# A change to a kernel

A Trainium2 kernel in raw Bass. Each change is traced through the code before it is run; then its result is given, and at the end why.

## The inputs

The reference program's inputs, by name, type and shape:

~~~text
L0_attn_a_x: float32 [16, 512, 256]
L0_attn_a_Wq: float32 [256, 256]
L0_attn_a_bq: float32 [256]
L0_attn_a_Wk: float32 [256, 256]
L0_attn_a_bk: float32 [256]
L0_attn_a_Wv: float32 [256, 256]
L0_attn_a_bv: float32 [256]
L0_attn_a_Wo: float32 [256, 256]
L0_attn_a_bo: float32 [256]
L0_attn_b_Wqkv: float32 [256, 768]
L0_attn_b_Wout: float32 [256, 256]
L0_attn_b_bout: float32 [256]
L0_ffn_w_gate: int32 [768, 256]
L0_ffn_w_up: int32 [768, 256]
L0_ffn_w_down: int32 [256, 768]
~~~

## The kernel

This version passes the check below. Parts that the changes do not touch are left out, as marked.

~~~python
import numpy as np
import concourse.bass as bass
from concourse import mybir
from concourse.alu_op_type import AluOpType as ALU
from contextlib import ExitStack
F32, F32R = mybir.dt.float32, mybir.dt.float32r
F16, BF16, I32 = mybir.dt.float16, mybir.dt.bfloat16, mybir.dt.int32
ACT = mybir.ActivationFunctionType
AX = mybir.AxisListType
SEQS, S, D = 16, 512, 256
HEADS, DH = 16, 16
HID = 768
P = 128
NT, KT, FT = S // P, D // P, HID // P
GROUPS = 4
PAIRS = HEADS // 2
PACK = HEADS // 2 * S + HEADS * S
HALF, GLOBALS = 32, 4
MASKED = -1e30
EPS = 1e-5
SM_SCALE = float(DH) ** -0.5
DEQUANT = float(np.float32(1.0 / 127.0))
EXACT = 2048.0
WINDOW = [(max(t * P - HALF, 0), min((t + 1) * P + HALF, S)) for t in range(NT)]
WINDOW[0] = (0, P + HALF + GLOBALS)
WIDE = [b - a + (GLOBALS if t else 0) for t, (a, b) in enumerate(WINDOW)]
UNITS_A = [[]] + [[(c, 0, 0), (c, 3, WIDE[0])] for c in range(4)] + [[(c, 1, 0), (c, 2, WIDE[1])] for c in range(4)]
UNITS_B = [[(c, 0, 0)] for c in range(4)] + [[(c, 1, 0), (c, 3, 3 * P)] for c in range(4)] + \
          [[(c, 2, 0), (c + 1, 2, 2 * P)] for c in (0, 2)]
WIDTH_A = [S] + [WIDE[0] + WIDE[3]] * 4 + [WIDE[1] + WIDE[2]] * 4
NU = {"A": len(UNITS_A), "B": len(UNITS_B)}
BATCHES = {"A": [(0,), (1, 2, 3, 4), (5, 6, 7, 8)], "B": [(0, 1, 2, 3), (4, 5, 6, 7), (8, 9)]}
LAGS = {"A": (4, 2, 2), "B": (2, 2, 2)}
BATCH_OF = {k: [b for b, units in enumerate(BATCHES[k]) for _ in units] for k in NU}
RING = 6
UNITS = {k: GROUPS * NU[k] for k in NU}
USES = GROUPS * 3
DEN_UNITS = HEADS * NT
SETDMA = 12 * 16
GU = {"OA": 2 + GROUPS, "OB": GROUPS, "F": 2 * FT, "PA": 4, "PB": 8, "VA": 0, "VB": 0}
DU = {"OA": 3, "OB": 2, "F": KT + 2, "PA": KT, "PB": KT, "VA": 1, "VB": 1}
LINKS = {"OA": 0, "OB": 1, "F": 4, "PA": 4, "PB": 4, "VA": 0, "VB": 0}
TICKS = 80
FIRST = {"A": 40, "B": 40}
def places(sums, o, norm, ffn, norm2, proj, v):
    at = [(k, n, sums[n]) for n in range(2) for k in ("S", "S1", "S2")]
    for n in range(GROUPS + 2):
        at += [("O", n, o[0] + o[1] * n), ("O1", n, o[0] + o[1] * n + 1), ("O2", n, o[0] + o[1] * n + 2)]
    for n, (first, turned) in enumerate((norm, norm2)):
        at += [(f"N{i}", n, first + d) for i, d in enumerate((0, 1, 3, 4, 5, 6))] + [("X", n, turned), ("X1", n, turned + 1)]
    for f in range(FT):
        at += [(k, f, ffn[0] + ffn[1] * f + d) for k, d in (("G", 0), ("U", 1), ("H", 2), ("I", 3), ("J", 4), ("D", ffn[2]))]
    for n in range(4):
        at += [(k, n, proj[0] + proj[1] * n + d) for k, d in (("T", 0), ("T1", 1), ("T2", 2), ("W", proj[2]), ("W1", proj[2] + 1), ("W2", proj[2] + 3))]
    at += [("V", 0, v[0]), ("V1", 0, v[1])]
    return sorted(at, key=lambda place: place[2])
PLACES = {"A": places(sums=(78, -1), o=(-1, 2), norm=(11, 19), ffn=(23, 3, 6), norm2=(45, 53), proj=(57, 4, 4), v=(12, 14)),
          "B": places(sums=(78, -1), o=(-1, 2), norm=(11, 19), ffn=(21, 3, 6), norm2=(43, 51), proj=(53, 5, 4), v=(12, 14))}
class Count:
    def __init__(self, const, per=0):
        self.const, self.per = const, per
    def __add__(self, k):
        return Count(self.const + k.const, self.per + k.per) if isinstance(k, Count) else Count(self.const + k, self.per)
    def __mul__(self, k):
        return Count(self.const * k, self.per * k)
    def at(self, turn):
        return self.const + self.per * turn if isinstance(turn, int) or not self.per else turn * self.per + self.const
class Block:
    def __init__(self, name, seq, parity, before):
        self.name, self.seq, self.parity = name, seq, parity
        total = lambda w: sum((before[k] * w[k] for k in before), Count(0))
        self.gu, self.d, self.link = total(GU), total(DU), total(LINKS)
        self.ln = before["F"] + before["PA"] + before["PB"]
        self.o = before["OA"] + before["OB"]
        self.f = before["F"]
        self.p = before["PA"] + before["PB"]
        self.pb = before["PB"]
class Slot:
    def __init__(self, att, blocks, before):
        self.att, self.blocks, self.early = att, {}, None
        for name, seq, parity in blocks:
            self.blocks[name] = Block(name, seq, parity, dict(before))
            before[name] = before[name] + 1
        b = self.blocks
        self.out = b.get("OA") or b.get("OB")
        self.ffn = b.get("F")
        self.proj = b.get("PA") or b.get("PB")
        self.v = b.get("VA") or b.get("VB")
        self.high_by_act = att is None or att[0] == "A"
    def steps(self, tick):
        for kind, n, at in PLACES[self.att[0] if self.att else "A"]:
            if kind[0] in "SO":
                block = self.early if kind[0] == "S" and n == 0 else self.out
            elif kind[0] == "V":
                block = self.v
            elif kind in "GUHIJD" or kind[0] in "NX" and n == 0:
                block = self.ffn
            else:
                block = self.proj
            if at == tick and block is not None and not (kind[0] == "W" and block.name == "PA"):
                yield kind, n, block
def schedule():
    c = Count
    before = {k: c(0) for k in GU}
    first = [Slot(None, [("PA", c(0), 0)], before), Slot(("A", c(0), 0, None), [("VA", c(0), 0), ("PA", c(1), 1)], before)]
    ev, od, ev2, od2 = c(0, 2), c(1, 2), c(2, 2), c(3, 2)
    def counts():
        return {"OA": c(0, 2), "OB": c(0, 2), "F": c(0, 4), "PB": c(0, 2), "PA": c(2, 2), "VA": c(1, 2), "VB": c(0, 2)}
    def turn(last):
        n = counts()
        return [
            Slot(("A", od, 1, ("A", ev)), [("OA", ev, 0), ("VA", od, 1), ("F", ev, 0), ("PB", ev, 0)], n),
            Slot(("B", ev, 0, ("A", od)), [("OA", od, 1), ("VB", ev, 0), ("F", od, 1), ("PB", od, 1)], n),
            Slot(("B", od, 1, ("B", ev)), [("OB", ev, 0), ("VB", od, 1), ("F", ev, 0)] + [("PA", ev2, 0)] * (not last), n),
            Slot(None if last else ("A", ev2, 0, ("B", od)),
                 [("OB", od, 1)] + [("VA", ev2, 0)] * (not last) + [("F", od, 1)] + [("PA", od2, 1)] * (not last), n),
        ]
    body, tail = turn(False), turn(True)
    for slots in (body, tail):
        for s, after in zip(slots, slots[1:]):
            s.early = after.out
    first[-1].early = body[0].out
    body[-1].early = Block("OA", ev2, 0, {k: c(v.const + v.per, v.per) for k, v in counts().items()})
    return first, body, tail
def pass_at(s, tick):
    first, tick = FIRST[s.att[0] if s.att else "A"], max(tick, 0)
    return (False, tick, first) if tick < first else (True, tick - first, TICKS - first)
def units_at(u, ticks, count):
    return range(u * count // ticks, (u + 1) * count // ticks)
def batches_due(kind, u):
    for j in range(GROUPS):
        for b, units in enumerate(BATCHES[kind]):
            if min(j * NU[kind] + units[-1] + LAGS[kind][b], UNITS[kind]) == u:
                yield j, b
def out_first(block):
    return GU[block.name] - GROUPS
def spread(ap, n):
    return bass.AP(tensor=ap.tensor, offset=ap.offset, ap=[list(x) for x in ap.ap] + [[0, n]])
def build(nc, x_in, Wq, bq, Wk, bk, Wv, bv, Wo, bo, Wqkv, Wout, bout, w_gate, w_up, w_down,
          cos_in, sin_in, masks_in, eye_in, sel_in, swap_in, strip_in, out):
    nc.disable_value_cache = True
    first, body, tail = schedule()
    ctx = ExitStack()
    with ctx:
        def sb(name, shape, dt):
            return ctx.enter_context(nc.sbuf_tensor(name, shape, dt))
        def sem(name):
            return ctx.enter_context(nc.semaphore(name))
# ... lines 149 to 155 left out
        w_u = sb("w_u", [P, KT, HID], F32R)
        w_d = sb("w_d", [P, FT, D], F32R)
        cos = sb("cos", [P, S], F32)
        sin = sb("sin", [P, S], F32)
# ... lines 160 to 199 left out
        o_sb = sb("o_sb", [P, GROUPS, S], F32)
        tmp = sb("tmp", [P, 4, S], F32)
        h = [sb(f"h{i}", [P, 2, S], F32R) for i in range(2)]
        s_bank = [ctx.enter_context(nc.psum_tensor(f"s_bank{i}", [P, S], F32)) for i in range(3)]
        o_bank = ctx.enter_context(nc.psum_tensor("o_bank", [P, S], F32))
        gu_bank = [ctx.enter_context(nc.psum_tensor(f"gu_bank{i}", [P, S], F32)) for i in range(2)]
        d_bank = ctx.enter_context(nc.psum_tensor("d_bank", [P, NT, D], F32))
        def d_half(i):
            return d_bank[:, 2 * i:2 * i + 2, :].rearrange("p a b -> p (a b)")
        def q_pack(b):
            return pack[:, b, 0:PAIRS * S].rearrange("p (n s) -> p n s", s=S)
        def k_pack(b):
            return pack[:, b, PAIRS * S:PACK].rearrange("p (n s) -> p n s", s=S)
        BUFFER = {("A", 0): 1, ("A", 1): 0, ("U", 0): 1, ("U", 1): 1, ("R", 0): 0, ("R", 1): 0}
# ... lines 214 to 246 left out
        gu_ready = sem("gu_ready")
        gu_taken = sem("gu_taken")
# ... lines 249 to 258 left out
        on_high = sem("on_high")
        on_ready = sem("on_ready")
        on_used = sem("on_used")
        tanh_ready = sem("tanh_ready")
        h_high = sem("h_high")
        h_ready = sem("h_ready")
        h_used = sem("h_used")
# ... lines 266 to 270 left out
        at = [0]
        def stage(*shape):
            n = int(np.prod(shape))
            a = st[:, at[0]:at[0] + n]
            at[0] += n
            names = "abc"[:len(shape)]
            return a.rearrange(f"p ({' '.join(names)}) -> p {' '.join(names)}", **dict(zip(names, shape)))
# ... lines 278 to 290 left out
        NW, NC = 12, 16
        block = ctx.enter_context(nc.Block())
        @block.sync
        def _(sp):
# ... lines 295 to 321 left out
            def load_q(kind, parity):
                rotated, qp = int(kind == "R"), q_pack(BUFFER[kind, parity])
                for j in range(GROUPS):
                    for n in range(4):
                        sp.dma_start(qp[32 * n:32 * n + 32, 2 * j:2 * j + 2, :], src[32 * j:32 * j + 32, rotated, 0, n // 2, :, :])\
                            .then_inc(packed[kind, parity, j], 16)
            def load_k(kind, parity):
                rotated, kp = int(kind == "R"), k_pack(BUFFER[kind, parity])
                for j in range(GROUPS):
                    for n in range(4):
                        for e in range(2):
                            r = slice(32 * j + DH * e, 32 * j + DH * e + DH)
                            sp.dma_start(kp[32 * n + DH * e:32 * n + DH * e + DH, 4 * j + e:4 * j + e + 3:2, :],
                                         src[r, rotated, 1, n % 2, :, :]).then_inc(packed[kind, parity, j], 16)
            def slot(s, turn):
                if s.proj and s.proj.name == "PA":
                    if s.proj.seq.const:
                        sp.wait_ge(biased, s.proj.p.at(turn))
                    sp.dma_start(x_next[:, :, :],
                                 x_in[bass.ds(s.proj.seq.at(turn), 1)].rearrange("a (t p) n -> p (a t) n", p=P))\
                        .then_inc(x_landed, 16)
                if s.v and s.v.name == "VA":
                    seq, parity = s.v.seq, s.v.parity
                    if not seq.per:
                        sp.wait_ge(filled, 1)
                    sp.wait_ge(d_taken, (s.v.d + 1).at(turn))
                    if seq.const:
                        sp.wait_ge(a_used, (seq * USES).at(turn))
                    for c in range(4):
                        first_head = 8 * (c // 2) + c % 2
                        sp.dma_start(v_glob[32 * c:32 * c + GLOBALS, c::4, :],
                                     v_aug[parity][0:GLOBALS, 0, first_head:first_head + 7:2, :]).then_inc(v_glob_in, 16)
                if s.att and s.att[0] == "B":
                    _, seq, parity, _ = s.att
                    sp.wait_ge(rot_ready, (seq * 4 + 4).at(turn))
                    if parity == 0:
                        sp.wait_ge(a_scores, ((seq + 2) * UNITS["A"]).at(turn))
                    else:
                        sp.wait_ge(b_scores, (seq * UNITS["B"]).at(turn))
                    load_q("R", parity)
                    load_k("R", parity)
                if s.out and s.out.name == "OB":
                    seq, parity = s.ffn.seq, s.ffn.parity
                    sp.wait_ge(d_taken, (s.ffn.d + DU["F"]).at(turn))
                    sp.dma_start(out[bass.ds(seq.at(turn), 1)].rearrange("a (t p) n -> p (a t) n", p=P),
                                 x[parity][:, :, :]).then_inc(x_stored[parity], 16)
                if s.proj:
                    name, seq, parity = s.proj.name, s.proj.seq, s.proj.parity
                    if name == "PB" and parity == 0:
                        sp.wait_ge(a_scores, ((seq + 1) * UNITS["A"]).at(turn))
                    elif name == "PB":
                        sp.wait_ge(den_scores, (seq * DEN_UNITS).at(turn))
                    elif parity == 0 and seq.per:
                        sp.wait_ge(den_scores, (seq * DEN_UNITS).at(turn))
                    elif seq.per:
                        sp.wait_ge(b_scores, ((seq + -1) * UNITS["B"]).at(turn))
                    else:
                        sp.wait_ge(cleared, parity + 1)
                    kind, per = ("U", 2) if name == "PB" else ("A", 1)
                    sp.wait_ge(gu_taken, (s.proj.gu + (per + 1)).at(turn))
                    load_q(kind, parity)
                    sp.wait_ge(gu_taken, (s.proj.gu + (3 * per + 1)).at(turn))
                    load_k(kind, parity)
            for s in first:
# ... lines 386 to 394 left out
        def _(pe):
# ... lines 396 to 420 left out
            pe.wait_ge(w_taken, 5)
            pe.wait_ge(w_staged, len(banks) - 5)
            pe.wait_ge(w_flag, 1)
            pe.transpose(gu_bank[0][0:1, 0:P], w_top, eye[:, :]).then_inc(w_turned, 1)
# ... lines 425 to 427 left out
            def unit_bank(u):
                return s_bank[u % 3]
            def split_passes(lhs, rhs):
                return ((lhs[0], rhs[0]), (lhs[1], rhs[0]), (lhs[0], rhs[1]))
            def outputs_taken(s, turn, j):
                kind, seq, parity, prev = s.att
                if j:
                    pe.wait_ge(a_out_taken if kind == "A" else b_out_taken, (seq * GROUPS + j).at(turn))
                elif prev:
                    kind, pseq = prev
                    pe.wait_ge(a_out_taken if kind == "A" else b_out_taken, ((pseq + 1) * GROUPS).at(turn))
            def value(parity, j, c, t, n):
                return v_aug[parity][:, t, 8 * (c // 2) + 2 * j + c % 2, 0:n]
# ... lines 441 to 544 left out
            def b_values(s, turn, j, batch):
# ... lines 546 to 554 left out
                last.then_inc(b_used, 1)
            def gu(block, k, turn):
                if (block.gu + (k - 1)).const > 0:
                    pe.wait_ge(gu_taken, (block.gu + (k - 1)).at(turn))
                return gu_bank[k % 2]
            def sums(block, n, turn):
                pe.wait_ge(a_out_taken, (block.seq * GROUPS + 2 * (n + 1)).at(turn))
                if n == 0:
                    pe.wait_ge(d_taken, block.d.at(turn))
                    banks = [d_half(0), d_half(1)]
                else:
                    banks = [gu(block, k, turn)[:, :] for k in range(2)]
                for jj in range(2):
                    for t in range(NT):
                        last = pe.transpose(banks[jj][:, t * P:(t + 1) * P], o_sb[:, 2 * n + jj, t * P:(t + 1) * P], eye[:, :])
                    if n or jj:
                        last.then_inc(gu_ready if n else d_ready, 1)
            def out_step(block, n, turn):
                w = wa_o if block.name == "OA" else wb_o
                if n < GROUPS:
                    bank = gu(block, out_first(block) + n, turn)
                    pe.wait_ge(spread_ready, (block.o * GROUPS + (n + 1)).at(turn))
                    for t in range(NT):
                        last = pe.transpose(bank[:, t * P:(t + 1) * P], tmp[:, n, t * P:(t + 1) * P], eye[:, :])
                    last.then_inc(gu_ready, 1)
                if n >= 2:
                    j = n - 2
                    if j == 0:
                        pe.wait_ge(d_taken, (block.d + (DU[block.name] - 2)).at(turn))
                    pe.wait_ge(on_ready, (block.o * GROUPS + (j + 1)).at(turn))
                    for t in range(NT):
                        for i, (a, b) in enumerate(split_passes(h, w)):
                            last = pe.matmul(d_bank[:, t, :], a[:, j % 2, t * P:(t + 1) * P], b[:, j, :],
                                             start=j == 0 and i == 0 and t % 2 == 0, stop=j == GROUPS - 1 and i == 2,
                                             skip_group_check=True)
                        if j == GROUPS - 1 and t % 2:
                            last.then_inc(d_ready, 1)
                    if j < GROUPS - 1:
                        last.then_inc(on_used, 1)
            def turn_x(block, turn):
                banks = [d_half(k) for k in range(KT)]
                if block.d.const:
                    pe.wait_ge(d_taken, block.d.at(turn))
                for t in range(NT):
                    pe.wait_ge(xn_ready, (block.ln * NT + (t + 1)).at(turn))
                    for k in range(KT):
                        last = pe.transpose(banks[k][:, t * P:(t + 1) * P], xn[:, t, k * P:(k + 1) * P], eye[:, :])
                        if t == NT - 1:
                            last.then_inc(d_ready, 1)
            def plain(a, exact):
                return a if exact else a.bitcast(F32)
            def x_there(block, part, k, turn):
                if part:
                    pe.wait_ge(d_taken, (block.d + (k + 1)).at(turn))
                else:
                    pe.wait_ge(xT_high, (block.ln * KT + (k + 1)).at(turn))
            def ffn_up(block, f, up, part, turn, exact):
                w = w_u if up else w_g
                if part == 0:
                    gu(block, 2 * f + up, turn)
                for k in range(KT):
                    if f == 0 and not up:
                        x_there(block, part, k, turn)
                    last = pe.matmul(gu_bank[up][:, :], plain(w[:, k, f * P:(f + 1) * P], exact), plain(xT[part][:, k, :], exact),
                                     start=k == 0 and part == 0, stop=k == KT - 1 and part == 1)
                if part:
                    last.then_inc(gu_ready, 1)
            def ffn_down(block, f, turn, exact):
                if f == 0:
                    pe.wait_ge(d_taken, (block.d + KT).at(turn))
                pe.wait_ge(h_ready, (block.f * FT + (f + 1)).at(turn))
                for t in range(NT):
                    for i in range(2):
# ... lines 628 to 632 left out
                if f < FT - 1:
                    last.then_inc(h_used, 1)
            def qk_step(block, n, turn):
                pa = block.name == "PA"
                bank = gu(block, n if pa else 2 * n, turn)
                w = wa_qk if pa else wb_qk
                for i, (part, w_part) in enumerate(((0, w[0]), (0, w[1]), (1, w[0]))):
                    for k in range(KT):
                        if n == 0 and i != 1:
                            x_there(block, part, k, turn)
                        last = pe.matmul(bank[:, :], w_part[:, k, n * P:(n + 1) * P], xT[part][:, k, :],
                                         start=k == 0 and i == 0, stop=k == KT - 1 and i == 2)
                last.then_inc(gu_ready, 1)
            def swap_step(block, n, turn):
                pe.wait_ge(gu_taken, (block.gu + (2 * n + 1)).at(turn))
                for i in range(2):
                    last = pe.matmul(gu_bank[1][:, :], swap[:, :], src[:, 0, n // 2, i, n % 2, :], start=i == 0, stop=i == 1)
                last.then_inc(gu_ready, 1)
            def v_step(block, turn):
                w = wa_v if block.name == "VA" else wb_v
# ... lines 653 to 661 left out
            def slot(s, turn, exact):
                values = {"A": a_values, "B": b_values}
                for tick in range(-1, TICKS):
                    second, u, ticks = pass_at(s, tick)
                    if s.att and tick >= 0:
                        kind = s.att[0]
                        if kind == "A" and second and u == 0:
                            turn_maxima(s, turn)
                        count = DEN_UNITS if kind == "B" and not second else UNITS[kind]
                        for i in units_at(u, ticks, count):
                            if kind == "A":
                                a_unit(s, turn, i, second)
                            else:
                                (b_unit if second else den_unit)(s, turn, i)
                            for j, b in batches_due(kind, i) if second else ():
                                values[kind](s, turn, j, b)
                    for kind, n, block in s.steps(tick):
                        if kind == "S" and block.name == "OA":
                            sums(block, n, turn)
                        elif kind == "O":
                            out_step(block, n, turn)
                        elif kind == "X":
                            turn_x(block, turn)
                        elif kind == "G" and n == 0:
                            for up, part in ((0, 0), (1, 0), (0, 1)):
                                ffn_up(block, n, up, part, turn, exact)
                        elif kind in "GU":
                            for part in range(int(kind == "U" and n == 0), 2):
                                ffn_up(block, n, int(kind == "U"), part, turn, exact)
                        elif kind == "D":
                            ffn_down(block, n, turn, exact)
                        elif kind == "T":
                            qk_step(block, n, turn)
                        elif kind == "W":
                            swap_step(block, n, turn)
                        elif kind == "V":
                            v_step(block, turn)
                if s.att:
                    for j, b in batches_due(s.att[0], UNITS[s.att[0]]):
                        values[s.att[0]](s, turn, j, b)
            def slots(exact):
                for s in first:
                    slot(s, 0, exact)
                with pe.Fori(0, SEQS // 2 - 1) as turn:
                    for s in body:
                        slot(s, turn, exact)
                for s in tail:
                    slot(s, SEQS // 2 - 1, exact)
# ... lines 710 to 714 left out
        def _(act):
# ... lines 716 to 729 left out
            def den_exponential(s, turn, u):
                _, seq, parity, _ = s.att
                hh, t = divmod(u, NT)
                act.wait_ge(den_scores, (seq * DEN_UNITS + (u + 1)).at(turn))
                act.activation(probs[:, u % 3, 0:S // 2].bitcast(BF16), s_bank[u % 3][:, :], ACT.Exp, scale=SM_SCALE,
                               accum_out=den[parity][:, hh // 4, t, hh % 4:hh % 4 + 1]).then_inc(den_exp, 1)
            def x_high(block, turn):
                for k in range(KT):
                    act.wait_ge(d_ready, (block.d + (k + 1)).at(turn))
                    act.activation(xT[0][:, k, :], d_half(k), ACT.Copy).then_inc(xT_high, 1)
            def on_high_step(block, n, turn):
                act.wait_ge(gu_taken, (block.gu + (out_first(block) + n + 1)).at(turn))
                if n >= 2:
                    act.wait_ge(on_used, (block.o * (GROUPS - 1) + (n - 1)).at(turn))
                act.activation(h[0][:, n % 2, :], o_sb[:, n, :], ACT.Copy).then_inc(on_high, 1)
            def half_tanh(block, f, turn):
                if f >= 2:
                    act.wait_ge(h_ready, (block.f * FT + (f - 1)).at(turn))
                act.wait_ge(gu_ready, (block.gu + (2 * f + 1)).at(turn))
                act.activation(tmp[:, f % 2, :], gu_bank[0][:, :], ACT.Tanh, scale=0.5 * DEQUANT).then_inc(tanh_ready, 1)
            def high(block, f, turn):
                act.wait_ge(gu_taken, (block.gu + (2 * f + 2)).at(turn))
                if f >= 2:
                    act.wait_ge(h_used, (block.f * (FT - 1) + (f - 1)).at(turn))
                act.activation(h[0][:, f % 2, :], tmp[:, f % 2, :], ACT.Copy).then_inc(h_high, 1)
            def qk_step(block, n, att, turn):
                pa = block.name == "PA"
                k = n if pa else 2 * n
                act.wait_ge(gu_ready, (block.gu + (k + 1)).at(turn))
                dst = src[:, 0, n // 2, 0, n % 2, :]
                if pa:
                    act.activation(dst, gu_bank[k % 2][:, :], ACT.Identity, bias=qk_bias[:, n:n + 1]).then_inc(qk_high, 1)
                else:
                    act.activation(dst, gu_bank[k % 2][:, :], ACT.Copy).then_inc(qk_high, 1)
            def rot_high_step(block, n, att, turn):
                if n == 0 and att[0] == "B":
                    for j in range(GROUPS):
                        act.wait_ge(packed["R", att[2], j], Count(SETDMA, SETDMA).at(turn))
                act.wait_ge(rot_sum, (block.seq * 4 + (n + 1)).at(turn))
                act.activation(src[:, 1, n // 2, 0, n % 2, :], tmp[:, 2 * (n % 2), :], ACT.Copy).then_inc(rot_high, 1)
            def slot(s, turn):
                for tick in range(-1, TICKS):
                    second, u, ticks = pass_at(s, tick)
                    if s.att and second:
                        if s.att[0] == "A" and u == 0:
                            act.wait_ge(ntop_turned, (s.att[1] + 1).at(turn))
                            act.activation(ntopT[:, :], s_bank[0][0:2 * HEADS, :], ACT.Copy).then_inc(ntopT_ready, 1)
                        for i in units_at(u, ticks, UNITS[s.att[0]]):
                            exp(s, turn, i)
                    elif s.att and s.att[0] == "B" and tick >= 0:
                        for d in units_at(u, ticks, DEN_UNITS):
                            den_exponential(s, turn, d)
                    for kind, n, block in s.steps(tick):
                        if kind == "O1" and n < GROUPS and s.high_by_act:
                            on_high_step(block, n, turn)
                        elif kind == "X":
                            x_high(block, turn)
                        elif kind == "U":
                            half_tanh(block, n, turn)
                        elif kind == "J" and s.high_by_act:
                            high(block, n, turn)
                        elif kind == "T1":
                            qk_step(block, n, s.att, turn)
                        elif kind == "W2":
                            rot_high_step(block, n, s.att, turn)
            for n in range(5, 16):
                act.wait_ge(w_turned, n + 1)
                bank = all_banks[n % len(all_banks)]
                if n < 13:
                    dst, k, half = (st_gT, st_uT)[(n - 5) // 4], (n - 5) // 2 % 2, (n - 5) % 2
                    act.activation(dst[:, k, half * 3 * P:(half + 1) * 3 * P], bank[:, 0:3 * P], ACT.Copy).then_inc(w_staged, 1)
                else:
                    f = 2 * (n - 13)
                    act.activation(st_dT[:, f:f + 2, :], bank.rearrange("p (k n) -> p k n", k=2), ACT.Copy).then_inc(w_staged, 1)
            act.wait_ge(c_in, 16 * NC)
            act.wait_ge(w_raw, 48)
            for s in first:
                slot(s, 0)
            with act.Fori(0, SEQS // 2 - 1) as turn:
# ... lines 809 to 813 left out
        def _(dve):
            done = [0]
            def then(ins):
                done[0] += 1
                ins.then_inc(prep, 1)
                dve.wait_ge(prep, done[0])
            def split(parts, a):
                then(dve.tensor_copy(parts[0], a))
                return dve.tensor_tensor(parts[1], a, parts[0].bitcast(F32), ALU.subtract)
            dve.memset(st_ocols, 0.0).then_inc(zeroed, 1)
            dve.memset(st_brows, 0.0).then_inc(zeroed, 1)
# ... lines 825 to 849 left out
            def split_b():
                split([w[:, :, :] for w in wb_qk], st_bqkv[:, :, 0:2 * D])
                split([w[:, :, :] for w in wb_v], st_bqkv[:, :, 2 * D:3 * D])
                split([w[:, :, :] for w in wb_o], st_brows).then_inc(wb_split, 1)
# ... lines 854 to 864 left out
            def minus_maxima(s, turn):
# ... lines 866 to 869 left out
                dve.wait_ge(top_link, (seq * 2 + 1).at(turn))
                dve.tensor_scalar(ntop[:, :, 0:HEADS], top[:, :, :], -1.0, None, ALU.mult).then_inc(top_link, 1)
                dve.wait_ge(top_link, (seq * 2 + 2).at(turn))
                dve.scalar_tensor_tensor(ntop[:, :, HEADS:2 * HEADS], top[:, :, :], -1.0, ntop[:, :, 0:HEADS],
                                         ALU.mult, ALU.subtract).then_inc(ntop_ready, 1)
            def take_out(s, turn, j):
                kind, seq, parity, _ = s.att
                used, taken = (a_used, a_out_taken) if kind == "A" else (b_used, b_out_taken)
                dve.wait_ge(used, (seq * USES + (j + 1) * 3).at(turn))
                dve.tensor_copy(o_sb[:, j, :], o_bank[:, :]).then_inc(taken, 1)
            def linked(block, n, ins, turn):
                ins.then_inc(link, 1)
                dve.wait_ge(link, (block.link + n).at(turn))
            def spread_group(block, j, turn):
                dst = tmp[:, j, :].rearrange("p (a b) -> p a b", b=32)
                if j % 2 == 0 and block.pb.const:
                    dve.wait_ge(rot_ready, (block.pb * 4 + (j // 2 - 1)).at(turn))
                dve.tensor_copy(dst, spread(rden[:, j, :, :].rearrange("p t c -> p (t c)"), 32)).then_inc(spread_ready, 1)
            def reciprocals(block, n, turn):
                if block.name == "OA":
                    for jj in range(2):
                        if n == 0:
                            dve.wait_ge(d_ready, (block.d + 1).at(turn))
                            bank = d_half(jj)
                        else:
                            dve.wait_ge(gu_ready, (block.gu + (jj + 1)).at(turn))
                            bank = gu_bank[jj][:, :]
                        a = bank.rearrange("p (t c r) -> p t c r", c=4, r=2 * DH)[:, :, :, DH]
                        ins = dve.reciprocal(rden[:, 2 * n + jj, :, :], a)
                        if n or jj:
                            ins.then_inc(gu_taken if n else d_taken, 1)
                    if not n:
                        dve.wait_ge(d_taken, (block.d + 1).at(turn))
                    else:
                        dve.wait_ge(gu_taken, (block.gu + 2).at(turn))
                elif n == 0:
                    dve.wait_ge(den_exp, ((block.seq + 1) * DEN_UNITS).at(turn))
                    linked(block, 1, dve.reciprocal(rden[:, :, :, :].rearrange("p j t c -> p (j t c)"),
                                                    den[block.parity][:, :, :, :].rearrange("p j t c -> p (j t c)")), turn)
            def out_step(block, n, turn):
                if n < GROUPS:
                    dve.wait_ge(gu_ready, (block.gu + (out_first(block) + n + 1)).at(turn))
                    dve.tensor_tensor(o_sb[:, n, :], o_sb[:, n, :], gu_bank[n % 2][:, :], ALU.mult).then_inc(gu_taken, 1)
                elif n == GROUPS + 1:
                    dve.wait_ge(biased, block.p.at(turn))
                    for t in (0, 2):
                        xs = x[block.parity][:, t:t + 2, :]
                        dve.wait_ge(d_ready, (block.d + (DU[block.name] - 1 + t // 2)).at(turn))
                        dve.tensor_tensor(xs, xs, d_bank[:, t:t + 2, :], ALU.add).then_inc(d_taken, 1)
            def on_high_step(block, n, turn):
                dve.wait_ge(gu_taken, (block.gu + (out_first(block) + n + 1)).at(turn))
                if n >= 2:
                    dve.wait_ge(on_used, (block.o * (GROUPS - 1) + (n - 1)).at(turn))
                dve.tensor_copy(h[0][:, n % 2, :], o_sb[:, n, :]).then_inc(on_high, 1)
            def on_low_step(block, n, turn):
                dve.wait_ge(on_high, (block.o * GROUPS + (n + 1)).at(turn))
                dve.tensor_tensor(h[1][:, n % 2, :], o_sb[:, n, :], h[0][:, n % 2, :].bitcast(F32), ALU.subtract).then_inc(on_ready, 1)
            def normalise(block, part, last, turn):
                xs = x_next if block.name == "PA" else x[block.parity]
                if part:
                    done = (0, 1, 0, 2, 3, 4)[part]
                    if done:
                        dve.wait_ge(link, (block.link + done).at(turn))
                if part == 0:
                    if block.name == "PA":
                        dve.wait_ge(x_landed, ((block.seq + 1) * 16).at(turn))
                    for t in range(NT):
                        if block.name != "PA" and t % 2 == 0:
                            dve.wait_ge(d_taken, (last.d + (DU[last.name] - 1 + t // 2)).at(turn))
                        ins = dve.bn_stats(stats[:, t, :], xs[:, t, :])
                    ins.then_inc(link, 1)
                elif part == 1:
                    dve.memset(pause[:, :], 0.0)
                    for t in range(NT):
                        ins = dve.bn_aggr(mv[:, t, :], stats[:, t, :])
                    ins.then_inc(mv_ready, 1)
                elif part == 2:
                    dve.wait_ge(root_ready, (block.ln + 1).at(turn))
                    dve.scalar_tensor_tensor(newton[:, :], root[:, :], -0.5, root[:, :], ALU.mult, ALU.mult).then_inc(link, 1)
                elif part == 3:
                    dve.tensor_tensor(newton[:, :], newton[:, :], veps[:, :], ALU.mult).then_inc(link, 1)
                elif part == 4:
                    dve.scalar_tensor_tensor(root[:, :], newton[:, :], 1.5, root[:, :], ALU.add, ALU.mult).then_inc(link, 1)
                else:
                    for t in range(NT):
                        dve.tensor_scalar(xn[:, t, :], xs[:, t, :], mv[:, t, 0:1], root[:, t:t + 1], ALU.subtract, ALU.mult)\
                            .then_inc(xn_ready, 1)
            def x_low(block, turn):
                for k in range(KT):
                    dve.wait_ge(xT_high, (block.ln * KT + (k + 1)).at(turn))
                    dve.tensor_tensor(xT[1][:, k, :], d_half(k), xT[0][:, k, :].bitcast(F32), ALU.subtract)\
                        .then_inc(d_taken, 1)
            def gated(block, f, turn):
                t = tmp[:, f % 2, :]
                dve.wait_ge(tanh_ready, (block.f * FT + (f + 1)).at(turn))
                dve.scalar_tensor_tensor(t, t, 1.0, gu_bank[0][:, :], ALU.add, ALU.mult).then_inc(gu_taken, 1)
            def hidden(block, f, turn):
                t = tmp[:, f % 2, :]
                k = block.gu + (2 * f + 1)
                dve.wait_ge(gu_taken, k.at(turn))
                dve.wait_ge(gu_ready, (k + 1).at(turn))
                dve.tensor_tensor(t, t, gu_bank[1][:, :], ALU.mult).then_inc(gu_taken, 1)
            def high(block, f, turn):
                dve.wait_ge(gu_taken, (block.gu + (2 * f + 2)).at(turn))
                if f >= 2:
                    dve.wait_ge(h_used, (block.f * (FT - 1) + (f - 1)).at(turn))
                dve.tensor_copy(h[0][:, f % 2, :], tmp[:, f % 2, :]).then_inc(h_high, 1)
            def add_ffn(block, turn):
                for t in (0, 2):
                    xs = x[block.parity][:, t:t + 2, :]
                    dve.wait_ge(d_ready, (block.d + (KT + 1 + t // 2)).at(turn))
                    dve.scalar_tensor_tensor(xs, d_bank[:, t:t + 2, :], 0.5 * DEQUANT ** 3, xs, ALU.mult, ALU.add)\
                        .then_inc(d_taken, 1)
            def qk_step(block, n, turn):
                pa = block.name == "PA"
                k = n if pa else 2 * n
                dve.wait_ge(qk_high, (block.p * 4 + (n + 1)).at(turn))
                hi, lo = src[:, 0, n // 2, 0, n % 2, :], src[:, 0, n // 2, 1, n % 2, :]
                if pa:
                    dve.scalar_tensor_tensor(lo, gu_bank[k % 2][:, :], qk_bias[:, n:n + 1], hi, ALU.add, ALU.subtract)\
                        .then_inc(gu_taken, 1)
                else:
                    dve.tensor_tensor(lo, gu_bank[0][:, :], hi, ALU.subtract)
                    if n >= 2:
                        dve.wait_ge(rot_ready, (block.seq * 4 + (n - 1)).at(turn))
                    dve.tensor_tensor(tmp[:, 2 * (n % 2), :], gu_bank[0][:, :], cos[:, :], ALU.mult).then_inc(gu_taken, 1)
            def swap_step(block, n, turn):
                dve.wait_ge(gu_ready, (block.gu + (2 * n + 2)).at(turn))
                dve.tensor_tensor(tmp[:, 2 * (n % 2) + 1, :], gu_bank[1][:, :], sin[:, :], ALU.mult).then_inc(gu_taken, 1)
            def v_step(block, turn):
                dve.wait_ge(d_ready, (block.d + 1).at(turn))
                if not block.seq.per:
                    dve.wait_ge(filled, 1)
                for t in range(NT):
# ... lines 1004 to 1010 left out
            def slot(s, turn):
                for tick in range(-1, TICKS):
                    second, u, ticks = pass_at(s, tick)
                    if s.att and s.att[0] == "A" and not second and tick >= 0:
                        for i in units_at(u, ticks, UNITS["A"]):
                            a_maxima(s, turn, i)
                        if u == ticks - 1:
                            minus_maxima(s, turn)
                    for i in units_at(u, ticks, UNITS[s.att[0]]) if s.att and second else ():
                        for j, b in batches_due(s.att[0], i):
                            if b == 2:
                                take_out(s, turn, j)
                    for kind, n, block in s.steps(tick):
                        if kind == "S1":
                            reciprocals(block, n, turn)
                        elif kind == "S2":
                            for j in (2 * n, 2 * n + 1):
                                spread_group(block, j, turn)
                        elif kind == "O1":
                            out_step(block, n, turn)
                            if n < GROUPS and not s.high_by_act:
                                on_high_step(block, n, turn)
                        elif kind == "O2" and n < GROUPS and not s.high_by_act:
                            on_low_step(block, n, turn)
                        elif kind[0] == "N":
                            normalise(block, int(kind[1]), s.ffn if n else s.out, turn)
                        elif kind == "X1":
                            x_low(block, turn)
                        elif kind == "H":
                            gated(block, n, turn)
                        elif kind == "I":
                            hidden(block, n, turn)
                        elif kind == "J" and not s.high_by_act:
                            high(block, n, turn)
                        elif kind == "D" and n == FT - 1:
                            add_ffn(block, turn)
                        elif kind == "T2":
                            qk_step(block, n, turn)
                        elif kind == "W1":
                            swap_step(block, n, turn)
                        elif kind == "V1":
                            v_step(block, turn)
                if s.att:
                    take_out(s, turn, GROUPS - 1)
            slot(first[0], 0)
            split_b()
            slot(first[1], 0)
            with dve.Fori(0, SEQS // 2 - 1) as turn:
                for s in body:
# ... lines 1060 to 1063 left out
        def _(pool):
            pool.memset(minus_half[:, :], -0.5).then_inc(pool_link, 1)
            pool.memset(eps[:, :], EPS).then_inc(pool_link, 1)
            for i in range(2):
                pool.memset(v_aug[i][:, :, :, :], 1.0)
            pool.memset(v_glob[:, :, :], 0.0).then_inc(filled, 1)
            pool.wait_ge(pool_link, 2)
            pool.wait_ge(c_in, 16 * NC)
            pool.wait_ge(w_raw, 48)
            pool.memset(k_pack(1).rearrange("p n s -> p (n s)").bitcast(F32), 0.0).then_inc(cleared, 1)
            def rsqrt(block, turn):
                pool.wait_ge(mv_ready, (block.ln + 1).at(turn))
                pool.tensor_tensor(veps[:, :], mv[:, :, 1], eps[:, :], ALU.add).then_inc(pool_link, 1)
                pool.wait_ge(pool_link, (block.ln + 3).at(turn))
                pool.tensor_tensor(root[:, :], veps[:, :], minus_half[:, :], ALU.pow).then_inc(root_ready, 1)
            def add_bias(block, turn):
                pool.wait_ge(xn_ready, ((block.ln + 1) * NT).at(turn))
                xs = x[block.parity]
                given = x_next if block.name == "PA" else xs
                if block.name == "PA" and block.seq.per:
                    pool.wait_ge(x_stored[block.parity], Count(16 * (block.seq.const // 2), 16 * (block.seq.per // 2)).at(turn))
                for t in range(NT):
                    ins = pool.tensor_tensor(xs[:, t, :], given[:, t, :], o_bias[block.name == "PB"][:, :], ALU.add)
                ins.then_inc(biased, 1)
            def on_low_step(block, n, turn):
                pool.wait_ge(on_high, (block.o * GROUPS + (n + 1)).at(turn))
                pool.tensor_tensor(h[1][:, n % 2, :], o_sb[:, n, :], h[0][:, n % 2, :].bitcast(F32), ALU.subtract)\
                    .then_inc(on_ready, 1)
            def ffn_step(block, f, turn):
                pool.wait_ge(h_high, (block.f * FT + (f + 1)).at(turn))
                pool.tensor_tensor(h[1][:, f % 2, :], tmp[:, f % 2, :], h[0][:, f % 2, :].bitcast(F32), ALU.subtract)\
                    .then_inc(h_ready, 1)
            def rotate(block, n, turn):
                t = 2 * (n % 2)
                pool.wait_ge(gu_taken, (block.gu + (2 * n + 2)).at(turn))
                pool.tensor_tensor(tmp[:, t, :], tmp[:, t, :], tmp[:, t + 1, :], ALU.add).then_inc(rot_sum, 1)
                pool.wait_ge(rot_high, (block.seq * 4 + (n + 1)).at(turn))
                pool.tensor_tensor(src[:, 1, n // 2, 1, n % 2, :], tmp[:, t, :], src[:, 1, n // 2, 0, n % 2, :], ALU.subtract)\
                    .then_inc(rot_ready, 1)
            def slot(s, turn):
                for tick in range(-1, TICKS):
                    for kind, n, block in s.steps(tick):
                        if kind == "O2" and n < GROUPS and s.high_by_act:
                            on_low_step(block, n, turn)
                        elif kind == "N1":
                            rsqrt(block, turn)
                        elif kind == "N5" and block.name != "F":
                            add_bias(block, turn)
                        elif kind == "J":
                            ffn_step(block, n, turn)
                        elif kind == "W2":
                            rotate(block, n, turn)
            slot(first[0], 0)
            pool.wait_ge(wb_split, 1)
            pool.memset(k_pack(0).rearrange("p n s -> p (n s)").bitcast(F32), 0.0).then_inc(cleared, 1)
            slot(first[1], 0)
            with pool.Fori(0, SEQS // 2 - 1) as turn:
                for s in body:
                    slot(s, turn)
            for s in tail:
                slot(s, SEQS // 2 - 1)
def shape_constants():
    i = np.arange(DH // 2, dtype=np.float32)
    theta = np.power(np.float32(10000.0), np.float32(-2.0) * (i - np.float32(1.0)) / np.float32(DH)).astype(np.float32)
    angle = (np.arange(S, dtype=np.float32)[:, None] * theta[None, :]).astype(np.float32)
    d = np.arange(P) % DH
    cos = np.cos(angle)[:, d // 2].T
    sin = np.sin(angle)[:, d // 2].T * np.where(d % 2, 1.0, -1.0)[:, None]
    r = np.arange(P)[:, None]
    masks = []
    for t in (0, 3, 1, 2):
        a, b = WINDOW[t]
        near = np.abs(r + t * P - np.arange(a, b)[None, :]) <= HALF
        if t:
            near = np.concatenate([near, np.ones((P, GLOBALS), bool)], 1)
        else:
            near = (near | (np.arange(a, b)[None, :] < GLOBALS)) & (r >= GLOBALS)
        masks.append(np.where(near, 0.0, MASKED))
    masks.append(np.where(r <= np.arange(P)[None, :], 0.0, MASKED))
    masks.append(np.eye(P))
    masks.append(np.tile(np.where(np.arange(P) % 32 < GLOBALS, 0.0, MASKED), (P, 1)))
    masks.append(np.ones((P, 1)))
    masks.append(r % 32 == np.arange(GLOBALS)[None, :])
    strip = r // 32 == np.arange(HEADS)[None, :] % 4
    sel = (np.arange(2 * HEADS)[:, None] % HEADS == np.arange(HEADS)[None, :])
    f = lambda a, t: np.ascontiguousarray(a, dtype=t)
    bf16 = lambda a: np.ascontiguousarray(f(a, np.float32).view(np.uint32) >> 16, dtype=np.uint16)
# ... lines 1151 to 1154 left out
_INS = ["L0_attn_a_x", "L0_attn_a_Wq", "L0_attn_a_bq", "L0_attn_a_Wk", "L0_attn_a_bk", "L0_attn_a_Wv", "L0_attn_a_bv",
        "L0_attn_a_Wo", "L0_attn_a_bo", "L0_attn_b_Wqkv", "L0_attn_b_Wout", "L0_attn_b_bout", "L0_ffn_w_gate",
        "L0_ffn_w_up", "L0_ffn_w_down"]
def kernel(**inputs):
# ... lines 1159 to 1165 left out
    for name, a in {**given, **shape_constants()}.items():
        arrays[f"in_{name}_dram"] = a
        args.append(nc.dram_tensor(f"in_{name}_dram", a.shape, _mybir.dt.from_np(a.dtype), kind="ExternalInput").ap())
    args.append(nc.dram_tensor("out_dram", (SEQS, S, D), _mybir.dt.float32, kind="ExternalOutput").ap())
# ... lines 1170 to 1173 left out
~~~

## The check

Each version is built for the chip and then run in the instruction-level simulator with its race detector on. The run must end, and the outputs must be finite and agree with the reference within bounds. A version can fail by a data race, a semaphore race, a deadlock, NaN or inf, wrong values, a read of memory that it has not written, or a refusal by the build. The simulator fills memory that was never written with NaN and refuses most reads of bytes that still belong to an earlier tile. The race detector takes semaphore waits and drains, with what follows from them, as order. Queue order serves between TensorE's matmuls and transposes, except in the row-tile case below; on another engine it does not order a compute instruction's write after an earlier compute instruction's read, whatever the distance. It also counts as data races, when nothing orders them, two engines on one PSUM bank and 32-partition quadrant, reads included; two matmuls from different row tiles of one tiling mode into one bank and quadrant; and two Pool instructions in which different Q7 cores both read or both write the same 16 partitions, the cores being counted from each operand's start partition. A wait on an engine's compute instruction covers its earlier compute instructions. Most reads of SBUF or PSUM bytes last written under another tensor's name are refused, padding included.

## Change 1, to the kernel above

~~~diff
--- before.py
+++ after.py
@@ -30,7 +30,7 @@
 WIDTH_A = [S] + [WIDE[0] + WIDE[3]] * 4 + [WIDE[1] + WIDE[2]] * 4
 NU = {"A": len(UNITS_A), "B": len(UNITS_B)}
 BATCHES = {"A": [(0,), (1, 2, 3, 4), (5, 6, 7, 8)], "B": [(0, 1, 2, 3), (4, 5, 6, 7), (8, 9)]}
-LAGS = {"A": (4, 2, 2), "B": (2, 2, 2)}
+LAGS = {"A": (4, 3, 2), "B": (2, 3, 2)}
 BATCH_OF = {k: [b for b, units in enumerate(BATCHES[k]) for _ in units] for k in NU}
 RING = 6
 UNITS = {k: GROUPS * NU[k] for k in NU}
@@ -54,8 +54,8 @@
         at += [(k, n, proj[0] + proj[1] * n + d) for k, d in (("T", 0), ("T1", 1), ("T2", 2), ("W", proj[2]), ("W1", proj[2] + 1), ("W2", proj[2] + 3))]
     at += [("V", 0, v[0]), ("V1", 0, v[1])]
     return sorted(at, key=lambda place: place[2])
-PLACES = {"A": places(sums=(78, -1), o=(-1, 2), norm=(11, 19), ffn=(23, 3, 6), norm2=(45, 53), proj=(57, 4, 4), v=(12, 14)),
-          "B": places(sums=(78, -1), o=(-1, 2), norm=(11, 19), ffn=(21, 3, 6), norm2=(43, 51), proj=(53, 5, 4), v=(12, 14))}
+PLACES = {"A": places(sums=(78, -1), o=(-1, 2), norm=(11, 19), ffn=(23, 3, 6), norm2=(45, 53), proj=(57, 4, 4), v=(13, 14)),
+          "B": places(sums=(78, -1), o=(-1, 2), norm=(11, 19), ffn=(21, 3, 6), norm2=(43, 51), proj=(53, 5, 4), v=(11, 14))}
 class Count:
     def __init__(self, const, per=0):
         self.const, self.per = const, per
@@ -86,7 +86,6 @@
         self.ffn = b.get("F")
         self.proj = b.get("PA") or b.get("PB")
         self.v = b.get("VA") or b.get("VB")
-        self.high_by_act = att is None or att[0] == "A"
     def steps(self, tick):
         for kind, n, at in PLACES[self.att[0] if self.att else "A"]:
             if kind[0] in "SO":
@@ -737,21 +736,11 @@
                 for k in range(KT):
                     act.wait_ge(d_ready, (block.d + (k + 1)).at(turn))
                     act.activation(xT[0][:, k, :], d_half(k), ACT.Copy).then_inc(xT_high, 1)
-            def on_high_step(block, n, turn):
-                act.wait_ge(gu_taken, (block.gu + (out_first(block) + n + 1)).at(turn))
-                if n >= 2:
-                    act.wait_ge(on_used, (block.o * (GROUPS - 1) + (n - 1)).at(turn))
-                act.activation(h[0][:, n % 2, :], o_sb[:, n, :], ACT.Copy).then_inc(on_high, 1)
             def half_tanh(block, f, turn):
                 if f >= 2:
                     act.wait_ge(h_ready, (block.f * FT + (f - 1)).at(turn))
                 act.wait_ge(gu_ready, (block.gu + (2 * f + 1)).at(turn))
                 act.activation(tmp[:, f % 2, :], gu_bank[0][:, :], ACT.Tanh, scale=0.5 * DEQUANT).then_inc(tanh_ready, 1)
-            def high(block, f, turn):
-                act.wait_ge(gu_taken, (block.gu + (2 * f + 2)).at(turn))
-                if f >= 2:
-                    act.wait_ge(h_used, (block.f * (FT - 1) + (f - 1)).at(turn))
-                act.activation(h[0][:, f % 2, :], tmp[:, f % 2, :], ACT.Copy).then_inc(h_high, 1)
             def qk_step(block, n, att, turn):
                 pa = block.name == "PA"
                 k = n if pa else 2 * n
@@ -780,14 +769,10 @@
                         for d in units_at(u, ticks, DEN_UNITS):
                             den_exponential(s, turn, d)
                     for kind, n, block in s.steps(tick):
-                        if kind == "O1" and n < GROUPS and s.high_by_act:
-                            on_high_step(block, n, turn)
-                        elif kind == "X":
+                        if kind == "X":
                             x_high(block, turn)
                         elif kind == "U":
                             half_tanh(block, n, turn)
-                        elif kind == "J" and s.high_by_act:
-                            high(block, n, turn)
                         elif kind == "T1":
                             qk_step(block, n, s.att, turn)
                         elif kind == "W2":
@@ -1028,9 +1013,9 @@
                                 spread_group(block, j, turn)
                         elif kind == "O1":
                             out_step(block, n, turn)
-                            if n < GROUPS and not s.high_by_act:
+                            if n < GROUPS:
                                 on_high_step(block, n, turn)
-                        elif kind == "O2" and n < GROUPS and not s.high_by_act:
+                        elif kind == "O2" and n < GROUPS:
                             on_low_step(block, n, turn)
                         elif kind[0] == "N":
                             normalise(block, int(kind[1]), s.ffn if n else s.out, turn)
@@ -1040,7 +1025,7 @@
                             gated(block, n, turn)
                         elif kind == "I":
                             hidden(block, n, turn)
-                        elif kind == "J" and not s.high_by_act:
+                        elif kind == "J":
                             high(block, n, turn)
                         elif kind == "D" and n == FT - 1:
                             add_ffn(block, turn)
@@ -1085,10 +1070,6 @@
                 for t in range(NT):
                     ins = pool.tensor_tensor(xs[:, t, :], given[:, t, :], o_bias[block.name == "PB"][:, :], ALU.add)
                 ins.then_inc(biased, 1)
-            def on_low_step(block, n, turn):
-                pool.wait_ge(on_high, (block.o * GROUPS + (n + 1)).at(turn))
-                pool.tensor_tensor(h[1][:, n % 2, :], o_sb[:, n, :], h[0][:, n % 2, :].bitcast(F32), ALU.subtract)\
-                    .then_inc(on_ready, 1)
             def ffn_step(block, f, turn):
                 pool.wait_ge(h_high, (block.f * FT + (f + 1)).at(turn))
                 pool.tensor_tensor(h[1][:, f % 2, :], tmp[:, f % 2, :], h[0][:, f % 2, :].bitcast(F32), ALU.subtract)\
@@ -1103,9 +1084,7 @@
             def slot(s, turn):
                 for tick in range(-1, TICKS):
                     for kind, n, block in s.steps(tick):
-                        if kind == "O2" and n < GROUPS and s.high_by_act:
-                            on_low_step(block, n, turn)
-                        elif kind == "N1":
+                        if kind == "N1":
                             rsqrt(block, turn)
                         elif kind == "N5" and block.name != "F":
                             add_bias(block, turn)
~~~

### Trace

1. The hunks in order.
- `LAGS`: the middle lag goes from 2 to 3 for A and B. It touches `batches_due`, so the position of `a_values`/`b_values` batch 1 on PE, the `probs` ring (`RING = 6`), `a_used`/`b_used` and `o_bank`.
- `PLACES`: "V" moves from tick 12 to 13 (A) and to 11 (B). It touches PE `v_step`, `d_bank`, `d_ready` and `d_taken`.
- `high_by_act` is removed.
- ACT loses `on_high_step` and `high`, with their waits on `gu_taken`, `on_used` and `h_used`.
- ACT's dispatch loses both branches.
- DVE runs `on_high_step`, `on_low_step` and `high` in every slot, touching `h[0]`, `h[1]`, `o_sb`, `tmp`, `on_high`, `on_ready` and `h_high`.
- Pool loses `on_low_step` (wait on `on_high`) and its dispatch.

2. Does batch order survive the new lag? For A, `NU = 9`, the due units are j·9+4, j·9+7 and j·9+10. For B, `NU = 10`, they are j·10+5, j·10+10 and j·10+11. At j=3, A gives 31, 34 and min(37,36)=36. B gives 35, min(40,40)=40 and min(41,40)=40. Both B batches at 40 fall in the end-of-slot loop and are yielded as b=1 then b=2. DVE `take_out` is keyed to b=2, whose lag is unchanged. The order holds.

3. Does the ring of 6 still suffice? `exp`, `a_values` and `b_values` are partly left out. The geometry can still be counted. The exponential of unit u reuses the slot of unit u−6, so it needs the batch of u−6 to have run. PE unit u+3 reuses `s_bank[u % 3]`, so it needs exponential u. For A batch 1 (units 1 to 4), the first reuser is unit 7, and PE first needs exponential 7 at unit 10. The batch is issued after unit 7. For B batch 1 (units 4 to 7), the reuser is unit 10, needed at unit 13, and the batch is issued after unit 10. The bound on the lag is 5, and 3 lies inside it. A's batch 2 of j is issued after unit j·9+10, and its first reuser is j·9+11. No cycle appears.

4. Does moving "V" alter the `d_ready`/`d_taken` sequence? The O steps lie at −1, 1, ..., 9, the last `d_ready` increments come from O5 at tick 9, and X lies at 19. Ticks 11 and 13 are both between them, so PE's increment order is unchanged. DVE increments `d_taken` at O1 n=5 (tick 10). What that step needs from PE was issued by tick 9. V1 stays at 14, after V in both tables. The PE waits in `v_step` are left out.

5. Removed ACT waits, gate bank. `half_tanh(f)` reads `gu_bank[0]` after `gu_ready ≥ gu+2f+1`. DVE `gated` follows it through `tanh_ready`. PE rewrites the bank after `gu_taken ≥ gu+2f+1`, which `gated` increments. That chain never used ACT's `high`. The write to `tmp[:, f % 2]` for f≥2 waits on `h_ready ≥ f−1`. Pool's `ffn_step(f−2)` gives that count after `h_high`, which now comes from DVE `high(f−2)`, the other reader of that slice.

6. For f=0 and 1, `tmp[:, 0..1]` was last read by the PE transposes in `out_step`. `gu_ready` on a later matmul covers those. The slice was written by DVE `spread_group`, which PE waited for through `spread_ready`. Both links stand.

7. Do earlier readers of `tmp` precede `spread_group`? DVE `high` reads `tmp[:, f % 2]` and increments `h_high`. Pool reads it and increments `h_ready`, and PE `ffn_down` waits on that. DVE `add_ffn` waits on `d_ready ≥ d+KT+1` and then `d+KT+2`, the second of which comes after the f=5 matmuls. This happens at tick 44 (A) or 42 (B), ahead of S2 at tick 78. The PB writes in `qk_step` at tick 59 and later also follow it.

8. `h[0]` and `h[1]` across the O and F uses.
- `on_high_step` n=0,1 has no `on_used` wait. The earlier readers are the previous slot's `ffn_down` (f=4,5) and Pool `ffn_step`, both covered on DVE by that slot's `add_ffn` wait.
- For n=2 and 3 it waits on `on_used ≥ o·3+1` and `o·3+2`. These come from PE j=0 and j=1, which waited on `on_ready` from the DVE `on_low_step` that read the slice.
- `high` f=0,1 follows the DVE wait on `d_ready` at tick 10, which covers PE j=2,3 and, through `on_ready`, the DVE low steps.
- Pool's write to `h[1]` in `ffn_step` waits on `h_high` and inherits all of this.

9. Same-engine read after write. The Trainium skill, "VectorE: DVE Perf Modes", warns that the drain does not make a DVE read of the previous DVE write safe without a semaphore. `on_high_step` waits on `gu_taken ≥ gu+out_first+n+1`, which the `out_step` just before it increments. For OA, `out_first = 2`, and two `reciprocals` increments precede it, so the count matches. `on_low_step` waits on `on_high`. `high` waits on `gu_taken ≥ gu+2f+2`, which comes from `hidden`.

10. `o_sb` reuse. `take_out(j)` overwrites `o_sb[:, j]` in the second pass, from tick 40 on. Its last readers are now the DVE high and low steps at ticks 0 to 7. They are ordered by `on_ready`, then PE j, then `d_ready`, which DVE waits on at tick 10. That wait precedes the overwrite.

11. Can the longer DVE queue deadlock in A slots? There `a_maxima` shares the queue.
- `on_high(2)` at tick 4 needs PE j=0 from tick 3. That needs `on_low(0)` at DVE tick 1 and `d_taken` from earlier reciprocals.
- PE j=3 at tick 9 needs `on_low(3)` at tick 7.
- `high(f)` at 27+3f needs D(f−2) at 23+3f. D(f) at 29+3f needs J(f) at 27+3f.

Every wait listed here points to an earlier tick, and in the first pass, of DVE's work, PE units wait only on maxima three units back.

12. Did ACT or Pool lean on the removed waits elsewhere? ACT `x_high` writes `xT[0]` after `d_ready` from PE, which covers earlier matmul reads. `qk_step` waits on `gu_ready`. Its order against SP's reads of `src` comes through PE's waits on `packed`, which are left out and untouched. `rot_high_step` keeps `packed` and `rot_sum`. Pool `rsqrt` waits on `mv_ready` from DVE, `add_bias` on `xn_ready` and `rotate` on `gu_taken`.

13. Semaphore sources. `on_high`, `on_ready` and `h_high` now each have one incrementing engine, with four, four and six increments per block, matching `GROUPS` and `FT`. The operands are SBUF, starting at partition 0, in the DVE functions that B slots already build. No space is added.

14. Forecast. No certain fault was found. The remaining risks are the left-out ring waits under lag 3 and the left-out PE waits of `v_step` at tick 11. The riskiest new access is DVE `on_high_step` n=0,1 writing `h[0]` in A slots, which is closed by `dve.wait_ge(d_ready, (block.d + (KT + 1 + t // 2)).at(turn))` in the previous `add_ffn`. The version is expected to pass.

Verdict before the run: it passes the check (chance of passing: 85 in 100).

### Result

The version passed the check.

## Why change 1 passed

A near version failed with a semaphore race:

~~~text
SemaphoreRace: DVE (I-24323) increments semaphore 170:on_ready from 6 to 7 and is not ordered after PE (I-12718)'s wait for it >= 6, which can be met by Pool (I-26677) (incremented it to 6) and also by this update: on hardware the wait may pass after either.
~~~

From that version to this one (the hunks that bear on the fault; 12 others are left out):

~~~diff
--- before.py
+++ after.py
@@ -43,9 +43,8 @@
 TICKS = 80
 FIRST = {"A": 40, "B": 40}
-def places(sums, early, o, norm, ffn, norm2, proj, v):
+def places(sums, o, norm, ffn, norm2, proj, v):
     at = [(k, n, sums[n]) for n in range(2) for k in ("S", "S1", "S2")]
     for n in range(GROUPS + 2):
-        first = early[n] if n < 2 else o[0] + o[1] * (n - 2)
-        at += [("O", n, first), ("O1", n, first + 1), ("O2", n, first + 2)]
+        at += [("O", n, o[0] + o[1] * n), ("O1", n, o[0] + o[1] * n + 1), ("O2", n, o[0] + o[1] * n + 2)]
     for n, (first, turned) in enumerate((norm, norm2)):
         at += [(f"N{i}", n, first + d) for i, d in enumerate((0, 1, 3, 4, 5, 6))] + [("X", n, turned), ("X1", n, turned + 1)]
@@ -56,7 +55,6 @@
     at += [("V", 0, v[0]), ("V1", 0, v[1])]
     return sorted(at, key=lambda place: place[2])
-PLACES = {"A": places(sums=(75, -1), early=(76, 77), o=(0, 2), norm=(11, 19), ffn=(23, 3, 6), norm2=(45, 53), proj=(57, 4, 4), v=(12, 14)),
-          "B": places(sums=(75, -1), early=(76, 77), o=(0, 2), norm=(11, 19), ffn=(21, 3, 6), norm2=(43, 51), proj=(53, 5, 4), v=(12, 14))}
-EARLY = {("S", 0), ("O", 0), ("O", 1)}
+PLACES = {"A": places(sums=(78, -1), o=(-1, 2), norm=(11, 19), ffn=(23, 3, 6), norm2=(45, 53), proj=(57, 4, 4), v=(13, 14)),
+          "B": places(sums=(78, -1), o=(-1, 2), norm=(11, 19), ffn=(21, 3, 6), norm2=(43, 51), proj=(53, 5, 4), v=(11, 14))}
 class Count:
     def __init__(self, const, per=0):
@@ -89,9 +87,8 @@
         self.proj = b.get("PA") or b.get("PB")
         self.v = b.get("VA") or b.get("VB")
-        self.high_by_act = att is None or att[0] == "A"
     def steps(self, tick):
         for kind, n, at in PLACES[self.att[0] if self.att else "A"]:
             if kind[0] in "SO":
-                block = self.early if (kind[0], n) in EARLY else self.out
+                block = self.early if kind[0] == "S" and n == 0 else self.out
             elif kind[0] == "V":
                 block = self.v
@@ -1031,7 +1014,7 @@
                         elif kind == "O1":
                             out_step(block, n, turn)
-                            if n < GROUPS and not s.high_by_act:
+                            if n < GROUPS:
                                 on_high_step(block, n, turn)
-                        elif kind == "O2" and n < GROUPS and not s.high_by_act:
+                        elif kind == "O2" and n < GROUPS:
                             on_low_step(block, n, turn)
                         elif kind[0] == "N":
@@ -1088,8 +1071,4 @@
                     ins = pool.tensor_tensor(xs[:, t, :], given[:, t, :], o_bias[block.name == "PB"][:, :], ALU.add)
                 ins.then_inc(biased, 1)
-            def on_low_step(block, n, turn):
-                pool.wait_ge(on_high, (block.o * GROUPS + (n + 1)).at(turn))
-                pool.tensor_tensor(h[1][:, n % 2, :], o_sb[:, n, :], h[0][:, n % 2, :].bitcast(F32), ALU.subtract)\
-                    .then_inc(on_ready, 1)
             def ffn_step(block, f, turn):
                 pool.wait_ge(h_high, (block.f * FT + (f + 1)).at(turn))
@@ -1106,7 +1085,5 @@
                 for tick in range(-1, TICKS):
                     for kind, n, block in s.steps(tick):
-                        if kind == "O2" and n < GROUPS and s.high_by_act:
-                            on_low_step(block, n, turn)
-                        elif kind == "N1":
+                        if kind == "N1":
                             rsqrt(block, turn)
                         elif kind == "N5" and block.name != "F":
~~~

The exposed place is `on_ready`. The rule behind the message: an increment that a wait does not count, but by which it can also be met, must be ordered after that wait or after the increments that it counts. Here only DVE `on_low_step` increments it, under `elif kind == "O2" and n < GROUPS:`, four times per block.

The near version kept `high_by_act` per slot, while `EARLY` ran groups 0 and 1 of a block in the previous slot. The block with `block.o` = 1 owns counts 5 to 8.
- Its groups 0 and 1 ran in an A slot on Pool, at ticks 78 and 79, giving 5 and 6.
- Its group 2 ran in the B slot on DVE at tick 2, giving 7.

PE's wait for j=1 is `block.o * GROUPS + (j + 1)` = 6, as in the message. I-24323 is therefore likely group 2's low step and I-26677 Pool's group 1 step. That DVE step follows `on_used` from j=0, which waited only for 5. It could supply the sixth count, and PE would then read `h[1][:, 1, :]` before Pool wrote it (not run).

The original passing kernel also had both engines on `on_ready`, but each block stayed on one engine. DVE's `out_step` wait on `gu_ready` placed its first increment after PE's waits of the previous block.

On a chip. No chip run of this version is shown, and a pass in the simulator leaves that open.

The trace in hindsight. Step 13 decided it: `on_ready` has one incrementing engine. Step 8's `on_used` and `d_ready` chains close the reuse of `h`.

Step 7 is false in "The PB writes in `qk_step` at tick 59 and later": PB also runs in a B slot, where T2 begins at 53 + 2 = 55. That still follows `add_ffn` at tick 42. Step 11's "`d_taken` from earlier reciprocals" holds for OA only: OB also runs in an A slot, where PE waits for `block.d`, a count given in the previous slot by `x_low`, so the wait still points backward.

Steps 3, 4, 7, 11 ("wait only on maxima three units back") and 12 (PE's `packed` waits) rested on left-out lines. The pass settles, for the simulator only, the ring under lag 3 and `v_step` at ticks 11 and 13.

To carry over. When a step that increments a counting semaphore moves between engines or slots, list which engine gives each count. Where two engines alternate, check that the later increment is ordered after the wait that the earlier count is meant to meet, or after the increments which that wait counts.
